# A change to a kernel

A Trainium2 kernel in raw Bass. Each change is traced through the code before it is run; then its result is given, and at the end why.

## The reference

~~~python
import numpy as np
import jax
import jax.numpy as jnp
def _softmax(x, axis=-1):
    return jax.nn.softmax(x, axis=axis)
def _gelu(x):
    return jax.nn.gelu(x, approximate=True)
def _silu(x):
    return jax.nn.silu(x)
def _sigmoid(x):
    return jax.nn.sigmoid(x)
def _layernorm(x, axis=-1, eps=1e-05):
    m = jnp.mean(x, axis=axis, keepdims=True)
    v = jnp.var(x, axis=axis, keepdims=True)
    return (x - m) / jnp.sqrt(v + eps)
def _scatter_add(tgt, idx, src, axis=0):
    return tgt.at[idx].add(src)
def _segment_sum(src, seg, n):
    return jax.ops.segment_sum(src, seg, n)
kernel_name = 'mk_prb_d1_jaxref_r4_607e33'
def setup_inputs(seed: int=0):
    np.random.seed(seed)
    _w = jnp.asarray
    def _L0_attn_setup():
        import jax, jax.numpy as jnp
        import numpy as np
        EMBED_DIM = 256
        NUM_HEADS = 16
        HEAD_DIM = EMBED_DIM // NUM_HEADS
        SCALING = HEAD_DIM ** (-0.5)
        key = jax.random.key(seed)
        k1, k2, k3, k4, k5 = jax.random.split(key, 5)
        B, S, E, H = (2, 512, EMBED_DIM, NUM_HEADS)
        x = jax.random.normal(k1, (B, S, E), dtype=jnp.float32)
        W_A = jax.random.normal(k2, (H, E), dtype=jnp.float32) * E ** (-0.5)
        W_V = jax.random.normal(k3, (E, E), dtype=jnp.float32) * E ** (-0.5)
        W_O = jax.random.normal(k4, (E, E), dtype=jnp.float32) * E ** (-0.5)
        b_O = jax.random.normal(k5, (E,), dtype=jnp.float32) * 0.01
        return {'x': x, 'W_A': W_A, 'W_V': W_V, 'W_O': W_O, 'b_O': b_O}
    _L0_attn_in = _L0_attn_setup()
    def _L0_ffn_setup():
        import jax, jax.numpy as jnp
        import numpy as np
        B, S, D, E, K = (4, 512, 256, 8, 2)
        H = 4 * D
        key = jax.random.key(seed)
        k0, k1, k2, k3 = jax.random.split(key, 4)
        x = jax.random.normal(k0, (B, S, D), dtype=jnp.float32)
        router_w = jax.random.normal(k1, (E, D), dtype=jnp.float32) * 0.02
        w1 = jax.random.normal(k2, (E, H, D), dtype=jnp.float32) * 0.02
        w2 = jax.random.normal(k3, (E, D, H), dtype=jnp.float32) * 0.02
        return {'x': x, 'router_w': router_w, 'w1': w1, 'w2': w2}
    _L0_ffn_in = _L0_ffn_setup()
    _d = {'L0_attn_x': _L0_attn_in['x'], 'L0_attn_W_A': _L0_attn_in['W_A'], 'L0_attn_W_V': _L0_attn_in['W_V'], 'L0_attn_W_O': _L0_attn_in['W_O'], 'L0_attn_b_O': _L0_attn_in['b_O'], 'L0_ffn_router_w': _L0_ffn_in['router_w'], 'L0_ffn_w1': _L0_ffn_in['w1'], 'L0_ffn_w2': _L0_ffn_in['w2']}
    _x0 = _d['L0_attn_x']
    _d['L0_attn_x'] = jax.random.normal(jax.random.fold_in(jax.random.key(seed), 1), (4, 1024, 256), dtype=_x0.dtype)
    del _x0
    return _d
def reference(L0_attn_x, L0_attn_W_A, L0_attn_W_V, L0_attn_W_O, L0_attn_b_O, L0_ffn_router_w, L0_ffn_w1, L0_ffn_w2):
    def _L0_attn_ref(x, W_A, W_V, W_O, b_O):
        import jax, jax.numpy as jnp
        import numpy as np
        EMBED_DIM = 256
        NUM_HEADS = 16
        HEAD_DIM = EMBED_DIM // NUM_HEADS
        SCALING = HEAD_DIM ** (-0.5)
        B, S, E = x.shape
        H, D = (NUM_HEADS, HEAD_DIM)
        z = jnp.einsum('bse,he->bsh', x, W_A) * SCALING
        z = jax.nn.softmax(z, axis=1)
        zp = jnp.transpose(z, (0, 2, 1))
        i = jnp.arange(S)[:, None]
        j = jnp.arange(S)[None, :]
        idx = (i - j) % S
        tril = (j <= i).astype(x.dtype)
        roll = zp[:, :, idx] * tril
        v = jnp.einsum('bse,fe->bsf', x, W_V).reshape(B, S, H, D)
        out = jnp.einsum('bhij,bjhd->bihd', roll, v).reshape(B, S, E)
        return jnp.einsum('bse,fe->bsf', out, W_O) + b_O
    def _L0_ffn_ref(x, router_w, w1, w2):
        import jax, jax.numpy as jnp
        import numpy as np
        B, S, D, E, K = (4, 512, 256, 8, 2)
        H = 4 * D
        b, s, d = x.shape
        e = router_w.shape[0]
        logits = jnp.einsum('bsd,ed->bse', x, router_w)
        probs = jax.nn.softmax(logits, axis=-1)
        topk_vals, topk_idx = jax.lax.top_k(probs, K)
        x_flat = x.reshape(b * s, d)
        vals = topk_vals.reshape(b * s, K)
        idx = topk_idx.reshape(b * s, K)
        out = jnp.zeros_like(x_flat)
        for eid in range(e):
            w = jnp.sum(jnp.where(idx == eid, vals, jnp.zeros((), x.dtype)), axis=-1)
            h = jax.nn.gelu(x_flat @ w1[eid].T, approximate=False)
            y = h @ w2[eid].T
            out = out + w[:, None] * y
        return out.reshape(b, s, d)
    x = L0_attn_x
    xn = _layernorm(x, axis=-1)
    x = x + _L0_attn_ref(xn, L0_attn_W_A, L0_attn_W_V, L0_attn_W_O, L0_attn_b_O) + _L0_ffn_ref(xn, L0_ffn_router_w, L0_ffn_w1, L0_ffn_w2)
    return x
_drawn_inputs = setup_inputs
def setup_inputs(seed=0):
    import zlib
    import numpy as np
    out = dict(_drawn_inputs(seed))
    spreads = {}
    factors = {'L0_attn_W_A': 2.862, 'L0_attn_b_O': 5.825}
    for name, (base, spread) in spreads.items():
        noise = np.random.default_rng([zlib.crc32(name.encode()), seed]).standard_normal(out[name].shape)
        drawn = base * np.exp(spread * noise) if base else spread * noise
        out[name] = jnp.asarray(drawn.astype(out[name].dtype))
    for name, factor in factors.items():
        out[name] = (out[name] * factor).astype(out[name].dtype)
    return out
~~~

## The kernel

This version passes the check below. Parts that the changes do not touch are left out, as marked.

~~~python
from contextlib import ExitStack
import concourse.bass as bass
from concourse import mybir
F32 = mybir.dt.float32
F16 = mybir.dt.float16
BF16 = mybir.dt.bfloat16
I32 = mybir.dt.int32
U32 = mybir.dt.uint32
ALU = mybir.AluOpType
ACT = mybir.ActivationFunctionType
AX = mybir.AxisListType
P = 128
B, S, D = 4, 1024, 256
NH, HD = 16, 16
NE, H = 8, 1024
TOK = B * S
NT = TOK // P
NJ = S // P
KD = D // P
KH = H // P
NP = 32
TS = 256
NTILE = (2 * TOK) // TS + NE - 1
NCOL = NTILE * TS // P
ROW = D + NE
PADROWS = 2 * P
NZ = S + P
HG = NH // NJ
NU = B * NJ
SH = 6
MAYBE = NU + NJ - SH
PC = 2
PIECE = 1024
NPIECE = NE * 4
PRE = 4
KB = 16
NBLK = 2 * NT // KB
NPAIR = NT // 2
BIG = 1e30
SCALE = float(HD) ** -0.5
EPS = 1e-5
C_ID, C_S, C_PAD, C_KEY, C_E = 0, P, P + NTILE, P + NTILE + NCOL, P + NTILE + NCOL + NE
C_F = C_E + NE
C_UT, C_ONE, C_NI = 0, P, 2 * P
C_B = 3 * P
C_TOK, C_IA, C_IR = 0, 2 * NT, 2 * NT + NCOL * KB
C_H = C_IR + P * KB
def build(nc, x, wlz, wvT, woT, b_o, w1T, w2T, const_f, const_b, const_h, zeros, out):
    x_g = x.rearrange("(b t p) d -> t p b d", p=P, t=NJ)
    x_cp = x.rearrange("(b a r) d -> b a (r d)", a=P, b=B)
    out_b = out[0:TOK, :].rearrange("(b a r) d -> b a (r d)", a=P, b=B)
    out_pair = out[0:TOK, :].rearrange("(g t p) d -> g p t d", p=P, t=2)
    w1_v = w1T.rearrange("e (k p) h -> e k p h", p=P)
    w2_v = w2T.rearrange("e (f c p) d -> e f p c d", p=P, f=2)
    with ExitStack() as ctx:
        xn_dram = nc.dram_tensor("xn_table", [TOK + PADROWS, ROW], F32).ap()
        z_dram = nc.dram_tensor("z_reversed", [B, NJ, HG, 2, NZ], BF16).ap()
        v_dram = nc.dram_tensor("v_halves", [P, 2 * NH * NJ * HD], BF16).ap()
        xn_g = xn_dram[0:TOK, :].rearrange("(b t p) d -> t p b d", p=P, t=NJ)
        xn_w8 = xn_dram[0:TOK, :].rearrange("(b t p) d -> p t b d", p=P, t=NJ)
        cursor = [16512]
        def sb(name, shape, dt, zone=None):
            size = 4 if dt in (F32, I32, U32) else 2
            for n in shape[1:]:
                size *= n
            c = cursor if zone is None else zone
            t = nc.alloc_sbuf_tensor_at(name, shape, dt, offset=c[0])
            c[0] += (size + 31) // 32 * 32
            return t
        w1_at = cursor[0]
        w1s = sb("w1s", [P, NE, 2, KD, H], BF16)
        w2_at = cursor[0]
        w2s = sb("w2s", [P, NE, KH, 2 * D], BF16)
        EXP = 2 * KD * H * 2
        xnT = sb("xnT", [P, NPAIR, 2 * D], F32, [w1_at + 4 * EXP])
        vtmp = sb("v_split3", [P, 2, NH, NJ, HD], BF16, [w1_at + 3 * EXP])
        ch = sb("const_h", [P, C_H], F16, [w1_at + 2 * EXP])
        xw = sb("x_normed", [P, NT, D], F32, [w2_at + 3 * EXP])
        zone = [w2_at + 3 * EXP]
        ohr = sb("onehot_r", [P, 2, P, KB], F16, zone)
        oha = sb("onehot_a", [P, 2, NCOL, KB], F16, zone)
        ohv = sb("onehot_v", [P, 2, NCOL, KB], F16, zone)
        ge = sb("tile_ge", [P, 2, NTILE, NE], F32, zone)
        idf = sb("list_f", [P, 2, NCOL], F32, zone)
        stage = [sb(f"w_stage{i}", [P, PIECE], F32, [w2_at + at * EXP + half * EXP // 2])
# ... lines 86 to 88 left out
        zone = [cursor[0]]
        vs = sb("v_split", [P, 3, 2, NH, NJ, HD], BF16)
        av = sb("attn_conv", [P, 3, 2, NH * HD, NJ // 2], F32, zone)
        assert zone[0] == cursor[0]
        zone = [cursor[0]]
        at = sb("attn_rows", [P, 4, D], F32, zone)
        y = sb("y", [P, 2, D], F32, zone)
        bo = sb("b_o", [P, D], F32, zone)
        xs = sb("x_sorted", [P, 2, 2, ROW], F32, zone)
        wo = sb("w_o", [P, KD, D], F32, zone)
        xT = sb("xT_split", [P, 2, KD, TS], BF16, zone)
        act = sb("gelu", [P, 2, 2 * TS], F32, zone)
        gh = sb("gelu_hi", [P, KH, TS], BF16, zone)
        gl_at = zone[0]
        gl = sb("gelu_lo", [P, KH, TS], BF16, zone)
        main_end = zone[0]
        zone = [cursor[0]]
# ... lines 106 to 109 left out
        t8 = sb("route_t8", [P, NT, NE], F32, zone)
# ... lines 111 to 123 left out
        zone = [gl_at]
# ... lines 125 to 145 left out
        tei = sb("tile_place", [P, NTILE + 1], I32)
        idt = sb("list", [P, NCOL], U32)
        g8 = sb("gate8", [P, 2, NE], F32)
        gate = sb("gate", [P, 2], F32)
        assert cursor[0] <= nc.sbuf_usable_end, (cursor[0], nc.sbuf_usable_end)
        bank = [ctx.enter_context(nc.psum_tensor(f"bank{i}", [P, 512], F32)) for i in range(4)]
        psz = ctx.enter_context(nc.psum_tensor("bank45", [P, 2, 512], F32))
        bank6 = ctx.enter_context(nc.psum_tensor("bank6", [P, 512], F32))
        bank7 = ctx.enter_context(nc.psum_tensor("bank7", [P, 512], F32))
        ps_t = (bank[0], bank[1], bank6, bank7)
        ps_lg = (bank[2], bank[3])
        ps_v = ps_t
        ps_cnt = bank[2][:, 0:2 * NE]
        ps_list = bank[2][:, P:P + NCOL]
        ps_h = [bank[0], bank[1], bank[2], bank[0]]
        ps_c = bank[3][:, 0:HG * P].rearrange("p (i c) -> p i c", c=HG * HD)
        ps_y = [psz[:, 0, 0:D], psz[:, 1, 0:D]]
        ps_x = bank6
        ps_ot, ps_o = bank7[:, 0:D], bank7[:, D:2 * D]
        ident = cf[:, C_ID:C_ID + P]
        def sems(text):
            return [ctx.enter_context(nc.semaphore(n)) for n in text.split()]
        cf_in, cb_in, ch_in, wcat_in, wv_in, wo_in, pads_out, x_out, xn_out, z_out, w8_out = sems(
            "cf_in cb_in ch_in wcat_in wv_in wo_in pads_out x_out xn_out z_out w8_out")
# ... lines 170 to 172 left out
        g_in = sems("g_in0 g_in1")
        v3_moved, acc_out = sems("v3_moved acc_out")
        consts_done, zpad_done, stats_done, aggr_done, std_done, rstd_done, coef_done, xn_done = sems(
            "consts_done zpad_done stats_done aggr_done std_done rstd_done coef_done xn_done")
# ... lines 177 to 179 left out
        ztp_done, zmax_done, zneg_done, zexp_done, zrec_done, zhi_done, zsplit_done = sems(
            "ztp_done zmax_done zneg_done zexp_done zrec_done zhi_done zsplit_done")
        route, rsub_done, route_exp, mask_done, gates_done, cnt_done, order_done = sems(
            "route rsub_done route_exp mask_done gates_done cnt_done order_done")
        cols_done, ohv_done, rows_done, listmm_done, list_done, tiles_done = sems(
            "cols_done ohv_done rows_done listmm_done list_done tiles_done")
        xtp_done, xhi_done, xlo_done, g1_done, gelu_done, glo_done, g2_done, y_done = sems(
            "xtp_done xhi_done xlo_done g1_done gelu_done glo_done g2_done y_done")
        g8_done, gate_done, conv_done, aoevac_done, aotp_done, aoT_done, wo_done, at_done = sems(
            "g8_done gate_done conv_done aoevac_done aotp_done aoT_done wo_done at_done")
        def evac_wait(eng, i):
            if i % 4 == 3:
                eng.wait_ge(evac_dve, i // 4 + 1)
            else:
                eng.wait_ge(evac_act, i - i // 4 + 1)
        def w_piece(place, q):
            if q < 2:
                return w1s[:, place, 0, q], w1s[:, place, 1, q], lambda s: s[:, :]
            half = w2s[:, place, (q - 2) * KH // 2:(q - 1) * KH // 2]
            return half[:, :, 0:D], half[:, :, D:2 * D], lambda s: s[:, :].rearrange("p (c d) -> p c d", d=D)
        def v_place(b):
            return vtmp if b == B - 1 else vs[:, b % (B - 1)]
        def acc_before(n):
            return 2 * n + min(max(n - 2, 0), NU) // 2
        def conv_at(n):
            if n < 4:
                return [PC + 2 * n, PC + 2 * n + 1]
            return [n + SH] if n + SH < NU else []
        def proj_at(n):
            if n < 4:
                return [0, 1] if n == 3 else []
            return [n - 2] if n - 2 < NU else []
        def for_tiles(eng, run):
            def units(n):
                run(n, [divmod(u, NJ) for u in conv_at(n)], [divmod(u, NJ) for u in proj_at(n)])
            for n in range(MAYBE):
                units(n)
            eng.wait_ge(tiles_done, 1)
            used = eng.value_load(tei[0:1, NTILE:NTILE + 1], min_val=2 * TOK // TS, max_val=NTILE)
            for n in range(MAYBE, NTILE):
                with eng.If(used > n):
                    units(n)
        block = ctx.enter_context(nc.Block())
        @block.sync
        def _(sp):
            def x_load(g):
                sp.dma_start(xw[:, B * g:B * (g + 1), :], x_g[g]).then_inc(x_in[g], 16)
            x_load(0)
            sp.dma_start(cf[:, :], const_f).then_inc(cf_in, 16)
            x_load(1)
            sp.dma_start(wcat[:, :, :], wlz.rearrange("(k p) n -> p k n", p=P)).then_inc(wcat_in, 16)
            for g in range(2, NJ):
                x_load(g)
            sp.dma_start(wv[:, :, :], wvT.rearrange("(k p) n -> p k n", p=P)).then_inc(wv_in, 16)
            sp.dma_start(cb[:, :], const_b).then_inc(cb_in, 16)
            sp.dma_start(ch[:, :], const_h).then_inc(ch_in, 16)
            for g in range(NJ):
                sp.wait_ge(xn_done, B * (g + 1))
                sp.dma_start(xn_g[g, :, :, 0:D], xw[:, B * g:B * (g + 1), :]).then_inc(xn_out, 16)
            sp.dma_start(xn_dram[TOK:TOK + PADROWS, :], zeros).then_inc(pads_out, 16)
            sp.dma_start(out[TOK:TOK + PADROWS, :], zeros[:, 0:D]).then_inc(pads_out, 16)
            sp.wait_ge(gates_done, 1)
            for j in range(NJ):
                sp.dma_start(xn_w8[:, j, :, D:ROW], t8[:, B * j:B * (j + 1), :]).then_inc(w8_out, 16)
            def load_piece(c):
                e = sp.value_load(e8i[0:1, 2, c // 4:c // 4 + 1], min_val=0, max_val=NE - 1)
                if c > PRE:
                    sp.wait_ge(wlo_done, c)
                _hi, _lo, view = w_piece(c // 4, c % 4)
                src = w1_v[e, c % 4] if c % 4 < 2 else w2_v[e, c % 4 - 2]
                sp.dma_start(view(stage[min(c, PRE)]), src).then_inc(stage_in[min(c, PRE)], 16)
            def toeplitz(u):
                src = z_dram[u // NJ, u % NJ]
                src = bass.AP(src.tensor, src.offset, [[1, P], [NZ, HG * 2], [1, S]])
                sp.dma_start(tz[:, u % 2].rearrange("p h l s -> p (h l) s"), src).then_inc(T_in[u % 2], 16)
            sp.wait_ge(order_done, 1)
            for c in range(PRE):
                load_piece(c)
            sp.wait_ge(zsplit_done, 1)
            for b in range(B):
                sp.dma_start(z_dram[b].rearrange("u h l s -> (u h) l s"), zhl[NP * b:NP * b + NH, :, :]
                             ).then_inc(z_out, 16)
            sp.wait_ge(z_out, 16 * B)
            for u in range(2):
                toeplitz(u)
            load_piece(PRE)
            sp.wait_ge(list_done, 1)
            sp.dma_start(wo[:, :, :], woT.rearrange("(k p) n -> p k n", p=P)).then_inc(wo_in, 16)
            sp.dma_start(bo[:, :], b_o.partition_broadcast(P)).then_inc(wo_in, 16)
            sp.wait_ge(vlo_done, NPAIR)
            sp.dma_start(v_dram[:, :], vtmp[:, :, :, :, :].rearrange("p l h j d -> p (l h j d)")
                         ).then_inc(v3_moved, 16)
            def reload(u):
                if u + 2 < NU:
                    sp.wait_ge(conv_done, u + 1)
                    toeplitz(u + 2)
            for u in range(PC):
                reload(u)
            for n in range(MAYBE):
                if 0 < n and n + PRE < NPIECE:
                    load_piece(n + PRE)
                for u in conv_at(n):
                    reload(u)
                if n == NJ + 1:
                    sp.wait_ge(aotp_done, NJ)
                    sp.wait_ge(v3_moved, 16)
                    sp.dma_start(vs[:, 0].rearrange("p l h j d -> p (l h j d)"),
                                 v_dram[:, :]).then_inc(v3_moved, 16)
        @block.gpsimd
        def _(pool):
            nc.gpsimd.memset(zhl[:, :, S:NZ], 0.0).then_inc(zpad_done, 1)
            for q in range(B):
                pool.wait_ge(x_in[2 * q + 1], 16)
                nc.gpsimd.dma_start(out_b[q], x_cp[q]).then_inc(x_out, 16)
            def gather(n):
                for m in range(2):
                    nc.gpsimd.indirect_dma_start(
                        out=xs[:, n % 2, m, :], out_offset=None, in_=xn_dram[:, :],
                        in_offset=bass.IndirectOffsetOnAxis(ap=idt[:, 2 * n + m:2 * n + m + 1], axis=0),
                    ).then_inc(g_in[n % 2], 16)
            def tile(n, convs, projs):
                ahead = acc_before(n)
                if n + 2 < NTILE:
                    pool.wait_ge(gate_done, n + 1)
                    pool.wait_ge(xtp_done, n + 1)
                    gather(n + 2)
                if projs and projs[-1][1] % 2 == 1:
                    add_rows(*projs[-1], ahead)
                    ahead = ahead + 1
                for m in range(2):
                    pool.wait_ge(y_done, 2 * n + m + 1)
                    if n == 0:
                        pool.wait_ge(x_out, 16 * B)
                    if m == 0 and n > 0:
                        pool.wait_ge(acc_out, 16 * ahead)
                    nc.gpsimd.indirect_dma_start(
                        out=out[:, :], out_offset=bass.IndirectOffsetOnAxis(
                            ap=idt[:, 2 * n + m:2 * n + m + 1], axis=0),
                        in_=y[:, m, :], in_offset=None, compute_op=ALU.add,
                    ).then_inc(acc_out, 16)
                if n >= MAYBE - 1:
                    pool.wait_ge(acc_out, 16 * acc_before(n + 1))
            def add_rows(b, j, ahead):
                pool.wait_ge(at_done, NJ * b + j + 1)
                pool.wait_ge(acc_out, 16 * ahead)
                k = (j - 1) % 4
                nc.gpsimd.dma_start(out_pair[(NJ // 2) * b + j // 2], at[:, k:k + 2, :],
                                    accum_op=ALU.add).then_inc(acc_out, 16)
            pool.wait_ge(xn_out, 16 * NJ)
            pool.wait_ge(w8_out, 16 * NJ)
            pool.wait_ge(pads_out, 32)
            pool.wait_ge(z_out, 16 * B)
            pool.wait_ge(list_done, 1)
            gather(0)
            gather(1)
            for_tiles(pool, tile)
        @block.scalar
        def _(a):
            def std_of(g):
                a.wait_ge(aggr_done, B * (g + 1))
                nc.scalar.activation(std[:, B * g:B * (g + 1)], mv[:, B * g:B * (g + 1), 1], ACT.Sqrt,
                                     bias=eps[:, :]).then_inc(std_done, 1)
            def norm(t):
                if t % B == 0:
                    a.wait_ge(coef_done, t // B + 1)
                nc.scalar.activation(xw[:, t, :], xw[:, t, :], ACT.Identity, bias=nmr[:, t:t + 1],
                                     scale=rstd[:, t:t + 1]).then_inc(xn_done, 1)
            def turned_in(i):
                if i % 4 == 3:
                    return
                a.wait_ge(tp_done, i + 1)
                nc.scalar.activation(xnT[:, i, :], ps_t[i % 4][:, :], ACT.Copy).then_inc(evac_act, 1)
            def v_hi(i):
                a.wait_ge(vmm_done, i + 1)
                b, j = i // 4, 2 * (i % 4)
                nc.scalar.activation(v_place(b)[:, 0, :, j:j + 2, :].rearrange("p h j d -> p j h d"),
                                     ps_v[i % 4].rearrange("p (j h d) -> p j h d", j=2, h=NH),
                                     ACT.Copy).then_inc(vhi_done, 1)
            def v_lo(i):
                a.wait_ge(vneg_done, i + 1)
                b, j = i // 4, 2 * (i % 4)
                nc.scalar.activation(v_place(b)[:, 1, :, j:j + 2, :].rearrange("p h j d -> p j h d"),
                                     ps_v[i % 4].rearrange("p (j h d) -> p j h d", j=2, h=NH),
                                     ACT.Copy).then_inc(vlo_done, 1)
            def split_hi(n, place, q):
                hi, _lo, view = w_piece(place, q)
                if n < 0:
                    a.wait_ge(stage_in[n + PRE], 16)
                    s = stage[n + PRE]
                else:
                    a.wait_ge(stage_in[PRE], 16 * (n + 1))
                    s = stage[PRE]
                nc.scalar.activation(hi, view(s), ACT.Copy).then_inc(whi_done, 1)
            def evacuate(u, b, j):
                a.wait_ge(conv_done, u + 1)
                dst = av[:, b % (B - 1), :, HG * HD * j:HG * HD * (j + 1), :].rearrange("p f c i -> p f i c")
                nc.scalar.activation(dst, ps_c.rearrange("p (f i) c -> p f i c", f=2),
                                     ACT.Copy).then_inc(aoevac_done, 1)
# ... lines 378 to 380 left out
            for g in range(NJ):
                for t in range(B * g, B * (g + 1)):
                    norm(t)
                if g + 1 < NJ:
                    std_of(g + 1)
                if g >= 1:
                    turned_in(2 * g - 2)
                    turned_in(2 * g - 1)
                if g == 6:
                    a.wait_ge(lg_done, NT // 2)
                    nc.scalar.activation(lgz[:, 0:NT // 2, :].rearrange("p t n -> p (t n)"), ps_lg[0][:, :],
                                         ACT.Copy).then_inc(lgA_done, 1)
            turned_in(NPAIR - 2)
            turned_in(NPAIR - 1)
            for i in range(NPAIR):
# ... lines 396 to 410 left out
                                         scale=zst[:, 3:4]).then_inc(zhi_done, 1)
                if i >= NPAIR - PRE:
                    c = i - (NPAIR - PRE)
                    split_hi(c - PRE, 0, c)
            v_lo(NPAIR - 1)
            nc.scalar.activation(warm[:, :], eps[:, :], ACT.Gelu)
            def x_hi(n):
                a.wait_ge(xtp_done, n + 1)
                nc.scalar.activation(xT[:, 0].rearrange("p k n -> p (k n)"), ps_x[:, :],
                                     ACT.Copy).then_inc(xhi_done, 1)
            def turned(b, j):
                a.wait_ge(aotp_done, NJ * b + j + 1)
                nc.scalar.activation(aoT[:, :, ::-1], ps_ot.rearrange("p (k n) -> p k n", k=KD),
                                     ACT.Copy).then_inc(aoT_done, 1)
            def tile(n, convs, projs):
                for q in range(4):
                    a.wait_ge(g1_done, 4 * n + q + 1)
                    if n > 0 or q >= 2:
                        a.wait_ge(glo_done, 4 * n + q - 1)
                    nc.scalar.activation(act[:, q % 2, :], ps_h[q][:, :], ACT.Gelu)
                    nc.scalar.activation(gh[:, 2 * q:2 * q + 2, :].rearrange("p c n -> p (c n)"), ps_h[q][:, :],
                                         ACT.Gelu).then_inc(gelu_done, 1)
                if len(convs) == 2:
                    evacuate(NJ * convs[0][0] + convs[0][1], *convs[0])
                if n + 1 < NTILE:
                    x_hi(n + 1)
                if projs:
                    turned(*projs[0])
                if convs:
                    evacuate(NJ * convs[-1][0] + convs[-1][1], *convs[-1])
                if len(projs) == 2:
                    turned(*projs[1])
                if n + PRE < NPIECE:
                    split_hi(n, *divmod(n + PRE, 4))
            x_hi(0)
            for u in range(PC):
                evacuate(u, 0, u)
            a.wait_ge(xn_out, 16 * NJ)
            for_tiles(a, tile)
        @block.tensor
        def _(pe):
            def turn(i):
                pe.wait_ge(xn_done, 2 * i + 2)
                if i >= 4:
                    evac_wait(pe, i - 4)
# ... lines 456 to 481 left out
            def minus_hi(i):
                b, j = i // 4, 2 * (i % 4)
                pe.wait_ge(vhi_done, i + 1)
                nc.tensor.matmul(ps_v[i % 4].rearrange("p (j h d) -> p j h d", j=2, h=NH), cb[:, C_NI:C_NI + P],
                                 v_place(b)[:, 0, :, j:j + 2, :].rearrange("p h j d -> p j h d"),
                                 start=False, stop=True, skip_group_check=True).then_inc(vneg_done, 1)
# ... lines 488 to 532 left out
            def convolve(u, b, j):
                pe.wait_ge(T_in[j % 2], 16 * (NJ // 2 * b + j // 2) + 16)
                if b == B - 1 and j == 0:
                    pe.wait_ge(v3_moved, 32)
                if u > 0:
                    pe.wait_ge(aoevac_done, u)
                for h in range(HG):
                    for k in range(NJ):
                        for tl, vl in ((0, 0), (0, 1), (1, 0)):
                            v = vs[:, b % (B - 1), vl, HG * j + h, 0:NJ - k, :]
                            ins = nc.tensor.matmul(ps_c[:, k:NJ, h * HD:(h + 1) * HD],
                                                   tz[:, j % 2, h, tl, (NJ - 1 - k) * P:(NJ - k) * P],
                                                   v,
                                                   start=(k == 0 and tl + vl == 0),
                                                   stop=(k == NJ - 1 and tl == 1), skip_group_check=True)
                ins.then_inc(conv_done, 1)
            def x_turn(n):
                pe.wait_ge(g_in[n % 2], 32 * (n // 2) + 32)
                if n > 0:
                    pe.wait_ge(xlo_done, n)
                for k in range(KD):
                    for m in range(2):
                        ins = nc.tensor.transpose(ps_x[:, k * TS + m * P:k * TS + (m + 1) * P],
                                                  xs[:, n % 2, m, k * P:(k + 1) * P], ident)
                ins.then_inc(xtp_done, 1)
            def turn_out(b, j):
                if j == 0:
                    pe.wait_ge(aoevac_done, NJ * b + NJ)
                if b + j > 0:
                    pe.wait_ge(at_done, NJ * b + j)
                for c in range(KD):
                    ins = nc.tensor.transpose(ps_ot[:, c * P:(c + 1) * P],
                                              av[:, b % (B - 1), j // 4, c * P:(c + 1) * P, j % 4], ident)
                ins.then_inc(aotp_done, 1)
            def project_out(b, j):
                pe.wait_ge(aoT_done, NJ * b + j + 1)
                for c in range(KD):
                    ins = nc.tensor.matmul(ps_o, aoT[:, c, :], wo[:, c, :], start=(c == 0), stop=(c == KD - 1))
                ins.then_inc(wo_done, 1)
            def tile(n, convs, projs):
                e = pe.value_load(tei[0:1, n:n + 1], min_val=0, max_val=NE - 1)
                pe.wait_ge(xlo_done, n + 1)
                split = 4 * (n // 4)
                if n < NPIECE:
                    pe.wait_ge(wlo_done, split + 2)
                for q in range(4):
                    if q == 3:
                        pe.wait_ge(gelu_done, 4 * n + 1)
                    elif n > 0:
                        pe.wait_ge(gelu_done, 4 * n if q == 0 else 4 * n + q - 3)
                    for c in (2 * q, 2 * q + 1):
                        o = ps_h[q][:, (c % 2) * TS:(c % 2 + 1) * TS]
                        for k in range(KD):
                            for wl, xl in ((0, 0), (0, 1), (1, 0)):
                                ins = nc.tensor.matmul(o, w1s[:, e, wl, k, c * P:(c + 1) * P], xT[:, xl, k, :],
                                                       start=(k == 0 and wl + xl == 0),
                                                       stop=(k == KD - 1 and wl == 1))
                    ins.then_inc(g1_done, 1)
                if len(convs) == 2:
                    convolve(NJ * convs[0][0] + convs[0][1], *convs[0])
                if n + 1 < NTILE:
                    x_turn(n + 1)
                if n == 3:
                    pe.wait_ge(wo_in, 32)
                if projs:
                    turn_out(*projs[0])
                if convs:
                    convolve(NJ * convs[-1][0] + convs[-1][1], *convs[-1])
                if projs and convs:
                    project_out(*projs[0])
                if len(projs) == 2:
                    turn_out(*projs[1])
                if n < NPIECE:
                    pe.wait_ge(wlo_done, split + 4)
                for m in range(2):
                    if n > 0:
                        pe.wait_ge(y_done, 2 * n + m - 1)
                    for c in range(KH):
                        if m == 0 and c % 2 == 0:
                            pe.wait_ge(glo_done, 4 * n + c // 2 + 1)
                        hi, lo = gh[:, c, m * P:(m + 1) * P], gl[:, c, m * P:(m + 1) * P]
                        nc.tensor.matmul(ps_y[m], hi, w2s[:, e, c, D:2 * D], start=(c == 0), stop=False)
                        nc.tensor.matmul(ps_y[m], hi, w2s[:, e, c, 0:D], start=False, stop=False)
                        ins = nc.tensor.matmul(ps_y[m], lo, w2s[:, e, c, 0:D], start=False, stop=(c == KH - 1))
                    ins.then_inc(g2_done, 1)
                    if m == 0 and projs and (len(projs) == 2 or not convs):
                        project_out(*projs[-1])
            convolve(0, 0, 0)
            pe.wait_ge(vlo_done, NPAIR)
            x_turn(0)
            convolve(1, 0, 1)
            pe.wait_ge(tiles_done, 1)
            for_tiles(pe, tile)
        @block.vector
        def _(v):
            nc.vector.memset(eps[:, :], EPS).then_inc(consts_done, 1)
# ... lines 629 to 632 left out
            def stats(t):
                if t % B == 0:
                    v.wait_ge(x_in[t // B], 16)
                nc.vector.bn_stats(st[:, t % NJ, :], xw[:, t, :]).then_inc(stats_done, 1)
            def aggr(t):
                v.wait_ge(stats_done, t + 1)
                nc.vector.bn_aggr(mv[:, t, :], st[:, t % NJ, :]).then_inc(aggr_done, 1)
            def coefs(g):
                lo, hi = B * g, B * (g + 1)
                v.wait_ge(std_done, g + 1)
                nc.vector.reciprocal(rstd[:, lo:hi], std[:, lo:hi]).then_inc(rstd_done, 1)
                v.wait_ge(rstd_done, g + 1)
                nc.vector.scalar_tensor_tensor(nmr[:, lo:hi], mv[:, lo:hi, 0], -1.0, rstd[:, lo:hi],
                                               ALU.mult, ALU.mult).then_inc(coef_done, 1)
            def turned_in(i):
                v.wait_ge(tp_done, i + 1)
                nc.vector.tensor_copy(xnT[:, i, :], ps_t[i % 4][:, :]).then_inc(evac_dve, 1)
            for t in range(NT):
                stats(t)
                if t >= 1:
                    aggr(t - 1)
                if t % B == 1 and t > B:
                    coefs(t // B - 1)
                if t % NJ == NJ - 1 and t > NJ:
                    turned_in(4 * (t // NJ) - 1)
            aggr(NT - 1)
            coefs(NJ - 1)
            turned_in(NPAIR - 1)
            v.wait_ge(lg_done, NT)
            nc.vector.tensor_copy(lgz[:, NT // 2:NT, :].rearrange("p t n -> p (t n)"), ps_lg[1][:, :]
                                  ).then_inc(lgB_done, 1)
            done = [0]
            def step(ins):
                done[0] += 1
                ins.then_inc(route, 1)
                v.wait_ge(route, done[0])
            def wide(col):
                return col.unsqueeze(2).to_broadcast([P, NT, NE])
# ... lines 671 to 675 left out
            def flat(z):
                return z[:, :, :].rearrange("p a b -> p (a b)")
# ... lines 678 to 773 left out
            step(nc.vector.tensor_reduce(tef[:, NTILE:NTILE + 1], e[0], AX.X, ALU.add))
            nc.vector.tensor_copy(tei[:, :], tef[:, :]).then_inc(tiles_done, 1)
            def split_lo(n, place, q):
                hi, lo, view = w_piece(place, q)
                v.wait_ge(whi_done, n + PRE + 1)
                s = stage[n + PRE] if n < 0 else stage[PRE]
                nc.vector.tensor_tensor(lo, view(s), hi, ALU.subtract).then_inc(wlo_done, 1)
            def x_lo(n):
                v.wait_ge(xhi_done, n + 1)
                nc.vector.tensor_tensor(xT[:, 1].rearrange("p k n -> p (k n)"), ps_x[:, :],
                                        xT[:, 0].rearrange("p k n -> p (k n)"), ALU.subtract).then_inc(xlo_done, 1)
            def gates(n):
                v.wait_ge(g_in[n % 2], 32 * (n // 2) + 32)
                nc.vector.tensor_tensor(g8[:, :, :], xs[:, n % 2, :, D:ROW],
                                        teoh[:, n:n + 1, :].to_broadcast([P, 2, NE]),
                                        ALU.mult).then_inc(g8_done, 1)
                v.wait_ge(g8_done, n + 1)
                nc.vector.tensor_reduce(gate[:, :], g8[:, :, :], AX.X, ALU.add).then_inc(gate_done, 1)
            def rows(b, j):
                v.wait_ge(wo_done, NJ * b + j + 1)
                nc.vector.tensor_tensor(at[:, j % 4, :], ps_o, bo[:, :], ALU.add).then_inc(at_done, 1)
            def tile(n, convs, projs):
                for q in range(4):
                    v.wait_ge(gelu_done, 4 * n + q + 1)
                    nc.vector.tensor_tensor(gl[:, 2 * q:2 * q + 2, :].rearrange("p c n -> p (c n)"),
                                            act[:, q % 2, :],
                                            gh[:, 2 * q:2 * q + 2, :].rearrange("p c n -> p (c n)"),
                                            ALU.subtract).then_inc(glo_done, 1)
                more = n + 1 < NTILE
                if more:
                    x_lo(n + 1)
                if n == 3:
                    v.wait_ge(wo_in, 32)
                if projs and convs:
                    rows(*projs[0])
                if n + PRE < NPIECE:
                    split_lo(n, *divmod(n + PRE, 4))
                for m in range(2):
                    v.wait_ge(g2_done, 2 * n + m + 1)
                    if n > 0:
                        v.wait_ge(acc_out, 16 * acc_before(n))
                    nc.vector.tensor_scalar(y[:, m, :], ps_y[m], gate[:, m:m + 1], None,
                                            ALU.mult).then_inc(y_done, 1)
                    if m == 0 and projs and (len(projs) == 2 or not convs):
                        rows(*projs[-1])
                if more:
                    gates(n + 1)
            for q in range(PRE):
                split_lo(q - PRE, 0, q)
            x_lo(0)
            gates(0)
            for_tiles(v, tile)
def kernel(**inputs):
    import numpy as np
    import ml_dtypes
    import concourse.bacc as bacc
    from concourse import mybir as mb
    from concourse.bass_utils import run_bass_kernel_spmd as run
    cf = np.zeros((P, C_F), np.float32)
    cf[:, C_ID:C_ID + P] = np.eye(P)
    cf[:, C_S:C_S + NTILE] = np.arange(NTILE)
    cf[:, C_PAD:C_PAD + NCOL] = TOK // 2 + (np.arange(NCOL) % 2)[None, :] * P + np.arange(P)[:, None]
    cf[:, C_KEY:C_KEY + NE] = NE - 1 - np.arange(NE)
    cf[:, C_E:C_E + NE] = np.arange(NE)
    cb = np.zeros((P, C_B), np.float32)
    cb[:, C_UT:C_UT + P] = np.triu(np.ones((P, P)), 1)
    cb[:, C_ONE:C_ONE + P] = 1
    cb[:, C_NI:C_NI + P] = -np.eye(P)
    cb = cb.astype(ml_dtypes.bfloat16)
    tok = np.arange(NT) % B * S + np.arange(NT) // B * P
    tok = tok[None, :] + np.arange(P)[:, None] - TOK // 2
    ch = np.zeros((P, C_H), np.float16)
    ch[:, C_TOK:C_TOK + 2 * NT] = np.repeat(tok + (tok >= 0), 2, axis=1)
    ch[:, C_IA:C_IA + NCOL * KB] = np.repeat(np.arange(NCOL), KB)
    ch[:, C_IR:C_IR + P * KB] = np.repeat(np.arange(P) + 1, KB)
    def laid(a, *order):
        a = np.asarray(a)
        return np.ascontiguousarray(a.transpose(order) if order else a)
    wlz = np.zeros((D, NP), np.float32)
    wlz[:, 0:NH] = laid(inputs["L0_attn_W_A"], 1, 0)
    wlz[:, NH:NH + NE] = laid(inputs["L0_ffn_router_w"], 1, 0)
    arrays = {
        "x": laid(inputs["L0_attn_x"]).reshape(TOK, D),
        "wlz": wlz,
        "wvT": laid(inputs["L0_attn_W_V"], 1, 0),
        "woT": laid(inputs["L0_attn_W_O"], 1, 0),
        "b_o": laid(inputs["L0_attn_b_O"]),
        "w1T": laid(inputs["L0_ffn_w1"], 0, 2, 1),
        "w2T": laid(inputs["L0_ffn_w2"], 0, 2, 1),
        "const_f": cf,
        "const_b": cb,
        "const_h": ch,
        "zeros": np.zeros((PADROWS, ROW), np.float32),
    }
    nc = bacc.Bacc("TRN2", target_bir_lowering=False, num_devices=1)
    args = [nc.dram_tensor(n, a.shape, mb.dt.from_np(a.dtype), kind="ExternalInput").ap() for n, a in arrays.items()]
    args.append(nc.dram_tensor("out", (TOK + PADROWS, D), F32, kind="ExternalOutput").ap())
    build(nc, *args)
    r = run(nc, [arrays], core_ids=[0])
    return r.results[0]["out"][0:TOK].reshape(B, S, D)
~~~

## The check

Each version is built for the chip and then run in the instruction-level simulator with its race detector on. The run must end, and the outputs must be finite and agree with the reference within bounds. A version can fail by a data race, a semaphore race, a deadlock, NaN or inf, wrong values, a read of memory that it has not written, or a refusal by the build. The simulator fills memory that was never written with NaN and refuses most reads of bytes that still belong to an earlier tile. The race detector takes semaphore waits and drains, with what follows from them, as order. Queue order serves between TensorE's matmuls and transposes, except in the row-tile case below; on another engine it does not order a compute instruction's write after an earlier compute instruction's read, whatever the distance. It also counts as data races, when nothing orders them, two engines on one PSUM bank and 32-partition quadrant, reads included; two matmuls from different row tiles of one tiling mode into one bank and quadrant; and two Pool instructions in which different Q7 cores both read or both write the same 16 partitions, the cores being counted from each operand's start partition. A wait on an engine's compute instruction covers its earlier compute instructions. Most reads of SBUF or PSUM bytes last written under another tensor's name are refused, padding included.

## Change 1, to the kernel above

~~~diff
--- before.py
+++ after.py
@@ -22,7 +22,7 @@
 TS = 256
 NTILE = (2 * TOK) // TS + NE - 1
 NCOL = NTILE * TS // P
-ROW = D + NE
+ROW = 2 * D + 2 * NE
 PADROWS = 2 * P
 NZ = S + P
 HG = NH // NJ
@@ -53,7 +53,7 @@
     w1_v = w1T.rearrange("e (k p) h -> e k p h", p=P)
     w2_v = w2T.rearrange("e (f c p) d -> e f p c d", p=P, f=2)
     with ExitStack() as ctx:
-        xn_dram = nc.dram_tensor("xn_table", [TOK + PADROWS, ROW], F32).ap()
+        xn_dram = nc.dram_tensor("xn_table", [TOK + PADROWS, ROW], BF16).ap()
         z_dram = nc.dram_tensor("z_reversed", [B, NJ, HG, 2, NZ], BF16).ap()
         v_dram = nc.dram_tensor("v_halves", [P, 2 * NH * NJ * HD], BF16).ap()
         xn_g = xn_dram[0:TOK, :].rearrange("(b t p) d -> t p b d", p=P, t=NJ)
@@ -76,6 +76,7 @@
         vtmp = sb("v_split3", [P, 2, NH, NJ, HD], BF16, [w1_at + 3 * EXP])
         ch = sb("const_h", [P, C_H], F16, [w1_at + 2 * EXP])
         xw = sb("x_normed", [P, NT, D], F32, [w2_at + 3 * EXP])
+        xh = [sb(f"x_halves{i}", [P, NT // 2, 2, D], BF16, [at]) for i, at in enumerate((w1_at, w2_at))]
         zone = [w2_at + 3 * EXP]
         ohr = sb("onehot_r", [P, 2, P, KB], F16, zone)
         oha = sb("onehot_a", [P, 2, NCOL, KB], F16, zone)
@@ -94,7 +95,7 @@
         at = sb("attn_rows", [P, 4, D], F32, zone)
         y = sb("y", [P, 2, D], F32, zone)
         bo = sb("b_o", [P, D], F32, zone)
-        xs = sb("x_sorted", [P, 2, 2, ROW], F32, zone)
+        xs = sb("x_sorted", [P, 2, 2, ROW], BF16, zone)
         wo = sb("w_o", [P, KD, D], F32, zone)
         xT = sb("xT_split", [P, 2, KD, TS], BF16, zone)
         act = sb("gelu", [P, 2, 2 * TS], F32, zone)
@@ -160,7 +161,6 @@
         ps_h = [bank[0], bank[1], bank[2], bank[0]]
         ps_c = bank[3][:, 0:HG * P].rearrange("p (i c) -> p i c", c=HG * HD)
         ps_y = [psz[:, 0, 0:D], psz[:, 1, 0:D]]
-        ps_x = bank6
         ps_ot, ps_o = bank7[:, 0:D], bank7[:, D:2 * D]
         ident = cf[:, C_ID:C_ID + P]
         def sems(text):
@@ -183,8 +183,8 @@
             "route rsub_done route_exp mask_done gates_done cnt_done order_done")
         cols_done, ohv_done, rows_done, listmm_done, list_done, tiles_done = sems(
             "cols_done ohv_done rows_done listmm_done list_done tiles_done")
-        xtp_done, xhi_done, xlo_done, g1_done, gelu_done, glo_done, g2_done, y_done = sems(
-            "xtp_done xhi_done xlo_done g1_done gelu_done glo_done g2_done y_done")
+        xT_in, hl_hi, hl_done, g1_done, gelu_done, glo_done, g2_done, y_done = sems(
+            "xT_in hl_hi hl_done g1_done gelu_done glo_done g2_done y_done")
         g8_done, gate_done, conv_done, aoevac_done, aotp_done, aoT_done, wo_done, at_done = sems(
             "g8_done gate_done conv_done aoevac_done aotp_done aoT_done wo_done at_done")
         def evac_wait(eng, i):
@@ -234,13 +234,14 @@
             sp.dma_start(cb[:, :], const_b).then_inc(cb_in, 16)
             sp.dma_start(ch[:, :], const_h).then_inc(ch_in, 16)
             for g in range(NJ):
-                sp.wait_ge(xn_done, B * (g + 1))
-                sp.dma_start(xn_g[g, :, :, 0:D], xw[:, B * g:B * (g + 1), :]).then_inc(xn_out, 16)
-            sp.dma_start(xn_dram[TOK:TOK + PADROWS, :], zeros).then_inc(pads_out, 16)
+                sp.wait_ge(hl_done, g + 1)
+                k = B * (g % (NJ // 2))
+                sp.dma_start(xn_g[g, :, :, 0:2 * D], xh[2 * g // NJ][:, k:k + B].rearrange("p t l d -> p t (l d)")).then_inc(xn_out, 16)
+            sp.dma_start(xn_dram[TOK:TOK + PADROWS, :], zeros.bitcast(BF16)).then_inc(pads_out, 16)
             sp.dma_start(out[TOK:TOK + PADROWS, :], zeros[:, 0:D]).then_inc(pads_out, 16)
             sp.wait_ge(gates_done, 1)
             for j in range(NJ):
-                sp.dma_start(xn_w8[:, j, :, D:ROW], t8[:, B * j:B * (j + 1), :]).then_inc(w8_out, 16)
+                sp.dma_start(xn_w8[:, j, :, 2 * D:ROW], t8[:, B * j:B * (j + 1), :].bitcast(BF16)).then_inc(w8_out, 16)
             def load_piece(c):
                 e = sp.value_load(e8i[0:1, 2, c // 4:c // 4 + 1], min_val=0, max_val=NE - 1)
                 if c > PRE:
@@ -252,6 +253,13 @@
                 src = z_dram[u // NJ, u % NJ]
                 src = bass.AP(src.tensor, src.offset, [[1, P], [NZ, HG * 2], [1, S]])
                 sp.dma_start(tz[:, u % 2].rearrange("p h l s -> p (h l) s"), src).then_inc(T_in[u % 2], 16)
+            def x_turn(n):
+                sp.wait_ge(g_in[n % 2], 32 * (n // 2) + 32)
+                if n > 0:
+                    sp.wait_ge(g1_done, 4 * n)
+                for m in range(2):
+                    sp.dma_start(xT[:, :, :, m * P:(m + 1) * P].rearrange("p l k n -> p (l k) n"),
+                                 xs[:, n % 2, m, 0:2 * D], transpose=True).then_inc(xT_in, 16)
             sp.wait_ge(order_done, 1)
             for c in range(PRE):
                 load_piece(c)
@@ -264,6 +272,7 @@
                 toeplitz(u)
             load_piece(PRE)
             sp.wait_ge(list_done, 1)
+            x_turn(0)
             sp.dma_start(wo[:, :, :], woT.rearrange("(k p) n -> p k n", p=P)).then_inc(wo_in, 16)
             sp.dma_start(bo[:, :], b_o.partition_broadcast(P)).then_inc(wo_in, 16)
             sp.wait_ge(vlo_done, NPAIR)
@@ -278,6 +287,7 @@
             for n in range(MAYBE):
                 if 0 < n and n + PRE < NPIECE:
                     load_piece(n + PRE)
+                x_turn(n + 1)
                 for u in conv_at(n):
                     reload(u)
                 if n == NJ + 1:
@@ -285,6 +295,11 @@
                     sp.wait_ge(v3_moved, 16)
                     sp.dma_start(vs[:, 0].rearrange("p l h j d -> p (l h j d)"),
                                  v_dram[:, :]).then_inc(v3_moved, 16)
+            sp.wait_ge(tiles_done, 1)
+            used = sp.value_load(tei[0:1, NTILE:NTILE + 1], min_val=2 * TOK // TS, max_val=NTILE)
+            for n in range(MAYBE, NTILE - 1):
+                with sp.If(used > n):
+                    x_turn(n + 1)
         @block.gpsimd
         def _(pool):
             nc.gpsimd.memset(zhl[:, :, S:NZ], 0.0).then_inc(zpad_done, 1)
@@ -301,7 +316,7 @@
                 ahead = acc_before(n)
                 if n + 2 < NTILE:
                     pool.wait_ge(gate_done, n + 1)
-                    pool.wait_ge(xtp_done, n + 1)
+                    pool.wait_ge(xT_in, 32 * (n + 1))
                     gather(n + 2)
                 if projs and projs[-1][1] % 2 == 1:
                     add_rows(*projs[-1], ahead)
@@ -344,6 +359,11 @@
                     a.wait_ge(coef_done, t // B + 1)
                 nc.scalar.activation(xw[:, t, :], xw[:, t, :], ACT.Identity, bias=nmr[:, t:t + 1],
                                      scale=rstd[:, t:t + 1]).then_inc(xn_done, 1)
+            def halves_hi(g):
+                k = B * (g % (NJ // 2))
+                a.wait_ge(xn_done, B * (g + 1))
+                nc.scalar.activation(xh[2 * g // NJ][:, k:k + B, 0, :], xw[:, B * g:B * (g + 1), :],
+                                     ACT.Copy).then_inc(hl_hi, 1)
             def turned_in(i):
                 if i % 4 == 3:
                     return
@@ -386,6 +406,7 @@
                 if g >= 1:
                     turned_in(2 * g - 2)
                     turned_in(2 * g - 1)
+                halves_hi(g)
                 if g == 6:
                     a.wait_ge(lg_done, NT // 2)
                     nc.scalar.activation(lgz[:, 0:NT // 2, :].rearrange("p t n -> p (t n)"), ps_lg[0][:, :],
@@ -414,10 +435,6 @@
                     split_hi(c - PRE, 0, c)
             v_lo(NPAIR - 1)
             nc.scalar.activation(warm[:, :], eps[:, :], ACT.Gelu)
-            def x_hi(n):
-                a.wait_ge(xtp_done, n + 1)
-                nc.scalar.activation(xT[:, 0].rearrange("p k n -> p (k n)"), ps_x[:, :],
-                                     ACT.Copy).then_inc(xhi_done, 1)
             def turned(b, j):
                 a.wait_ge(aotp_done, NJ * b + j + 1)
                 nc.scalar.activation(aoT[:, :, ::-1], ps_ot.rearrange("p (k n) -> p k n", k=KD),
@@ -432,8 +449,6 @@
                                          ACT.Gelu).then_inc(gelu_done, 1)
                 if len(convs) == 2:
                     evacuate(NJ * convs[0][0] + convs[0][1], *convs[0])
-                if n + 1 < NTILE:
-                    x_hi(n + 1)
                 if projs:
                     turned(*projs[0])
                 if convs:
@@ -442,7 +457,6 @@
                     turned(*projs[1])
                 if n + PRE < NPIECE:
                     split_hi(n, *divmod(n + PRE, 4))
-            x_hi(0)
             for u in range(PC):
                 evacuate(u, 0, u)
             a.wait_ge(xn_out, 16 * NJ)
@@ -546,15 +560,6 @@
                                                    start=(k == 0 and tl + vl == 0),
                                                    stop=(k == NJ - 1 and tl == 1), skip_group_check=True)
                 ins.then_inc(conv_done, 1)
-            def x_turn(n):
-                pe.wait_ge(g_in[n % 2], 32 * (n // 2) + 32)
-                if n > 0:
-                    pe.wait_ge(xlo_done, n)
-                for k in range(KD):
-                    for m in range(2):
-                        ins = nc.tensor.transpose(ps_x[:, k * TS + m * P:k * TS + (m + 1) * P],
-                                                  xs[:, n % 2, m, k * P:(k + 1) * P], ident)
-                ins.then_inc(xtp_done, 1)
             def turn_out(b, j):
                 if j == 0:
                     pe.wait_ge(aoevac_done, NJ * b + NJ)
@@ -571,7 +576,7 @@
                 ins.then_inc(wo_done, 1)
             def tile(n, convs, projs):
                 e = pe.value_load(tei[0:1, n:n + 1], min_val=0, max_val=NE - 1)
-                pe.wait_ge(xlo_done, n + 1)
+                pe.wait_ge(xT_in, 32 * (n + 1))
                 split = 4 * (n // 4)
                 if n < NPIECE:
                     pe.wait_ge(wlo_done, split + 2)
@@ -590,8 +595,6 @@
                     ins.then_inc(g1_done, 1)
                 if len(convs) == 2:
                     convolve(NJ * convs[0][0] + convs[0][1], *convs[0])
-                if n + 1 < NTILE:
-                    x_turn(n + 1)
                 if n == 3:
                     pe.wait_ge(wo_in, 32)
                 if projs:
@@ -619,7 +622,6 @@
                         project_out(*projs[-1])
             convolve(0, 0, 0)
             pe.wait_ge(vlo_done, NPAIR)
-            x_turn(0)
             convolve(1, 0, 1)
             pe.wait_ge(tiles_done, 1)
             for_tiles(pe, tile)
@@ -644,6 +646,12 @@
                 v.wait_ge(rstd_done, g + 1)
                 nc.vector.scalar_tensor_tensor(nmr[:, lo:hi], mv[:, lo:hi, 0], -1.0, rstd[:, lo:hi],
                                                ALU.mult, ALU.mult).then_inc(coef_done, 1)
+            def halves_lo(g):
+                k = B * (g % (NJ // 2))
+                half = xh[2 * g // NJ]
+                v.wait_ge(hl_hi, g + 1)
+                nc.vector.tensor_tensor(half[:, k:k + B, 1, :], xw[:, B * g:B * (g + 1), :], half[:, k:k + B, 0, :],
+                                        ALU.subtract).then_inc(hl_done, 1)
             def turned_in(i):
                 v.wait_ge(tp_done, i + 1)
                 nc.vector.tensor_copy(xnT[:, i, :], ps_t[i % 4][:, :]).then_inc(evac_dve, 1)
@@ -655,8 +663,12 @@
                     coefs(t // B - 1)
                 if t % NJ == NJ - 1 and t > NJ:
                     turned_in(4 * (t // NJ) - 1)
+                if t % B == 3 and t >= 3 * B:
+                    halves_lo(t // B - 3)
             aggr(NT - 1)
             coefs(NJ - 1)
+            for g in range(NJ - 3, NJ):
+                halves_lo(g)
             turned_in(NPAIR - 1)
             v.wait_ge(lg_done, NT)
             nc.vector.tensor_copy(lgz[:, NT // 2:NT, :].rearrange("p t n -> p (t n)"), ps_lg[1][:, :]
@@ -778,13 +790,9 @@
                 v.wait_ge(whi_done, n + PRE + 1)
                 s = stage[n + PRE] if n < 0 else stage[PRE]
                 nc.vector.tensor_tensor(lo, view(s), hi, ALU.subtract).then_inc(wlo_done, 1)
-            def x_lo(n):
-                v.wait_ge(xhi_done, n + 1)
-                nc.vector.tensor_tensor(xT[:, 1].rearrange("p k n -> p (k n)"), ps_x[:, :],
-                                        xT[:, 0].rearrange("p k n -> p (k n)"), ALU.subtract).then_inc(xlo_done, 1)
             def gates(n):
                 v.wait_ge(g_in[n % 2], 32 * (n // 2) + 32)
-                nc.vector.tensor_tensor(g8[:, :, :], xs[:, n % 2, :, D:ROW],
+                nc.vector.tensor_tensor(g8[:, :, :], xs[:, n % 2, :, 2 * D:ROW].bitcast(F32),
                                         teoh[:, n:n + 1, :].to_broadcast([P, 2, NE]),
                                         ALU.mult).then_inc(g8_done, 1)
                 v.wait_ge(g8_done, n + 1)
@@ -800,8 +808,6 @@
                                             gh[:, 2 * q:2 * q + 2, :].rearrange("p c n -> p (c n)"),
                                             ALU.subtract).then_inc(glo_done, 1)
                 more = n + 1 < NTILE
-                if more:
-                    x_lo(n + 1)
                 if n == 3:
                     v.wait_ge(wo_in, 32)
                 if projs and convs:
@@ -820,7 +826,6 @@
                     gates(n + 1)
             for q in range(PRE):
                 split_lo(q - PRE, 0, q)
-            x_lo(0)
             gates(0)
             for_tiles(v, tile)
 def kernel(**inputs):
@@ -863,7 +868,7 @@
         "const_f": cf,
         "const_b": cb,
         "const_h": ch,
-        "zeros": np.zeros((PADROWS, ROW), np.float32),
+        "zeros": np.zeros((PADROWS, ROW // 2), np.float32),
     }
     nc = bacc.Bacc("TRN2", target_bir_lowering=False, num_devices=1)
     args = [nc.dram_tensor(n, a.shape, mb.dt.from_np(a.dtype), kind="ExternalInput").ap() for n, a in arrays.items()]
~~~

### Trace

1. The hunks in order.
 - `ROW` 264 to 528; `xn_table` and `x_sorted` become BF16.
 - New `x_halves0/1` at `w1_at` and `w2_at`.
 - `ps_x` and the xtp/xhi/xlo semaphores go; `xT_in`, `hl_hi` and `hl_done` arrive.
 - SP stores `xh` instead of `xw`, and gate columns through bitcasts.
 - SP gains `x_turn`, a DMA transpose of `xs` into `xT`, plus a conditional tail.
 - Pool waits on `xT_in`.
 - ACT gains `halves_hi` and loses `x_hi`; PE loses `x_turn`; Vector gains `halves_lo` and loses `x_lo`.
 - `gates` reads a float32 view; `zeros` gets ROW//2 columns.

2. Do the row formats agree? A table row is 512 bf16 halves plus 16 bf16 slots, which hold 8 float32 gates: 1056 bytes, as before (264*4). `xs` stays 2*2*528*2 = 4224 bytes, so later offsets do not move. `xs[:, n % 2, :, 2 * D:ROW].bitcast(F32)` starts 1024 bytes into a row, a multiple of 4, and gives [P,2,8]. `zeros` is [256,264] float32, so its bitcast is [256,528]; `zeros[:, 0:D]` still fits. The formats agree.

3. Are the halves computed from finished data? For g=0, `halves_hi(0)` waits `xn_done` 4 and writes `xh[0][:, 0:4, 0, :]`. `halves_lo(0)` runs at t=15 and waits `hl_hi` 1. For g=4 it runs at t=31, after `turned_in(11)`, with k=0 in `xh[1]`. For g=5,6,7 it runs after `coefs(7)`. ACT never waits on `hl_done`. `halves_hi(7)` needs pairs 12 and 13 turned, and the Vector evacuation of pair 11 they may need lies at t=31, earlier. No cycle. Hi plus lo is the same split as before, taken before the transpose, so the values hold.

4. Is the transpose legal and laid out rightly? The source is [128,512] bf16 and the row start 1056*m is a multiple of 32. The dtype is 2 bytes, the destination is SBUF, and the queue is SP. The Trainium skill's DMA page requires exactly these and allows only one transposing stream in flight at a time; all transposes here come from SP. Columns are ordered (l, k, p), and `"p l k n -> p (l k) n"` merges strides 512 and 256 cleanly into [P,4,128]. That matches `xT[:, l, k, :]`.

5. Semaphore `xT_in`: `x_turn(n)` adds 32. `x_turn(n+1)` waits `g1_done` 4(n+1), which PE produces only after its own wait for `xT_in` 32(n+1). The two turns therefore never overlap, and neither the PE nor the Pool wait can be met by a later turn. Overwriting `xT` is covered by the same `g1_done`. `gather(n+2)` waits `xT_in` 32(n+1) and `gate_done` n+1, so both readers of the `xs` slot are done.

6. Does SP deadlock? At n=0: `x_turn(1)` needs gather(1), issued at the start, and `g1_done` 4. Tile 0 gets that far with `xT_in` 32. Then reload(2) and reload(3) wait for the convolutions of tile 0, which use T(2) and T(3) from the earlier reload(0) and reload(1). Middle, n=10: `load_piece(14)` needs `wlo_done` 14 from tile 9, and `x_turn(11)` needs gather(11) from Pool tile 9. MAYBE is 34, so the last unconditional one is `x_turn(34)`, gather(34) coming from tile 32. In the tail n=34..37, `used > n` means tile n ran; gather(n+1) came from tile n-1. For used=35, `x_turn(35)` uses gather(35) from unconditional tile 33. Closed.

7. What did the removed waits carry? Vector's rewrite of `gate` still follows its `g8_done` wait, which covers the earlier reads. `g8` is rewritten after `gelu_done`, and ACT had waited `glo_done`, which covers the last reduce. `gh` is protected by `g1_done`, which covers the previous tile's second matmuls. These close.

8. Who overwrites `xh`, and after what? EXP is 8192 bytes. Each `xh` is 16*2*256*2 = 16384 bytes, so places 0 and 1 of `w1s` and of `w2s`. SP's reads, `sp.dma_start(xn_g[g...], xh[...]).then_inc(xn_out, 16)`, finish only when `xn_out` counts them. Place 0 of `w1s` holds the blocks of g=0,1; place 0 of `w2s` those of g=4,5.

9. The first writers of place 0 are `split_hi(c - PRE, 0, c)` for i=12..15. `split_hi(-4, 0, 0)` writes 2048 bytes at `w1_at`, which are tiles k=0,1 of `xh[0]`. Its printed wait is `a.wait_ge(stage_in[n + PRE], 16)`. The stage load was issued after `sp.wait_ge(order_done, 1)`; SP has no wait on `xn_out` anywhere. ACT's `a.wait_ge(xn_out, 16 * NJ)` stands after this, just before `for_tiles`. In the old version it sufficed, since the stored source was `xw` in places 3 to 6 of `w2s`, untouched by these four pieces.

10. Could another chain supply it? SP's later loads share its queue with the stores, and by the Trainium skill's DMA page a later descriptor's completion on one SDMA engine's queue shows that an earlier one has finished reading; that may supply it, though the page tells authors to wait on the completion semaphore. Vector must wait for `xn_out` before `onehot_r` is laid over old `xw` bytes, and that wait lies in omitted lines. The one-hots need positions that follow from counts, and `order_done` looks earlier. A route through PE (list_block before values 12) would also be in omitted lines. No printed wait on `xn_out` closes it.

11. `split_lo(-4..-1)` writes the lo halves after all routing on Vector, where the one-hot wait probably covers it. The first four stages sit in `w2s` places whose numbers are omitted; if place 1 is among them, a stage DMA overwrites `xh[1]` of g=6,7 with the same missing wait.

12. A second moved write: `x_turn(0)` writes `xT` after `list_done` and `g_in`. Formerly ACT's write came after PE's `pe.wait_ge(vlo_done, NPAIR)`. `xT` lies 13440 bytes above the shared cursor, over routing scratch whose layout is omitted. `xs` and `wo` beside it are already written after `list_done`, so this is only a lesser risk.

13. Weighing: layout, values, transposes, counts and the tail hold. The open access is `split_hi` of the first expert over `xh` bytes that the `xn_out` DMAs read, with the only printed ACT wait on `xn_out` coming too late. The forecast is a data race there, met before any tile runs. The doubt is that omitted lines could order it.

Verdict before the run: it fails with a data race (chance of passing: 41 in 100).

### Result

The version produced NaN or inf.

~~~text
NonfiniteError: route_t8_83 has 5 nan elements, 0.06103515625%
~~~

## Trying a fix

The message counts 5 NaN in `route_t8_83`: 5 over 0.06103515625% is 8192 elements, the size of `t8[:, B * j:B * (j + 1), :].bitcast(BF16)`, 128*4*8 float32 gates seen as bf16 pairs. The low half of a finite gate is arbitrary mantissa bits, and some spell a bf16 NaN or inf. The change's BF16 `xn_table` set this off. The gather would read the same bits, so mending one store is too little. A repair can carry gates as float32 throughout. A float32 table and `xs` do: two packed halves make a finite float32 when the upper one is finite, and only the transpose needs a BF16 view. Step 9's missing `xn_out` wait is mended too, on SP before the weight loads, which lead to every write over `xh`.

~~~diff
--- before.py
+++ after.py
@@ -23,5 +23,5 @@
 NTILE = (2 * TOK) // TS + NE - 1
 NCOL = NTILE * TS // P
-ROW = 2 * D + 2 * NE
+ROW = D + NE
 PADROWS = 2 * P
 NZ = S + P
@@ -54,5 +54,5 @@
     w2_v = w2T.rearrange("e (f c p) d -> e f p c d", p=P, f=2)
     with ExitStack() as ctx:
-        xn_dram = nc.dram_tensor("xn_table", [TOK + PADROWS, ROW], BF16).ap()
+        xn_dram = nc.dram_tensor("xn_table", [TOK + PADROWS, ROW], F32).ap()
         z_dram = nc.dram_tensor("z_reversed", [B, NJ, HG, 2, NZ], BF16).ap()
         v_dram = nc.dram_tensor("v_halves", [P, 2 * NH * NJ * HD], BF16).ap()
@@ -96,5 +96,5 @@
         y = sb("y", [P, 2, D], F32, zone)
         bo = sb("b_o", [P, D], F32, zone)
-        xs = sb("x_sorted", [P, 2, 2, ROW], BF16, zone)
+        xs = sb("x_sorted", [P, 2, 2, ROW], F32, zone)
         wo = sb("w_o", [P, KD, D], F32, zone)
         xT = sb("xT_split", [P, 2, KD, TS], BF16, zone)
@@ -237,10 +237,10 @@
                 sp.wait_ge(hl_done, g + 1)
                 k = B * (g % (NJ // 2))
-                sp.dma_start(xn_g[g, :, :, 0:2 * D], xh[2 * g // NJ][:, k:k + B].rearrange("p t l d -> p t (l d)")).then_inc(xn_out, 16)
-            sp.dma_start(xn_dram[TOK:TOK + PADROWS, :], zeros.bitcast(BF16)).then_inc(pads_out, 16)
+                sp.dma_start(xn_g[g, :, :, 0:D], xh[2 * g // NJ][:, k:k + B].rearrange("p t l d -> p t (l d)").bitcast(F32)).then_inc(xn_out, 16)
+            sp.dma_start(xn_dram[TOK:TOK + PADROWS, :], zeros).then_inc(pads_out, 16)
             sp.dma_start(out[TOK:TOK + PADROWS, :], zeros[:, 0:D]).then_inc(pads_out, 16)
             sp.wait_ge(gates_done, 1)
             for j in range(NJ):
-                sp.dma_start(xn_w8[:, j, :, 2 * D:ROW], t8[:, B * j:B * (j + 1), :].bitcast(BF16)).then_inc(w8_out, 16)
+                sp.dma_start(xn_w8[:, j, :, D:ROW], t8[:, B * j:B * (j + 1), :]).then_inc(w8_out, 16)
             def load_piece(c):
                 e = sp.value_load(e8i[0:1, 2, c // 4:c // 4 + 1], min_val=0, max_val=NE - 1)
@@ -260,6 +260,7 @@
                 for m in range(2):
                     sp.dma_start(xT[:, :, :, m * P:(m + 1) * P].rearrange("p l k n -> p (l k) n"),
-                                 xs[:, n % 2, m, 0:2 * D], transpose=True).then_inc(xT_in, 16)
+                                 xs[:, n % 2, m, 0:D].bitcast(BF16), transpose=True).then_inc(xT_in, 16)
             sp.wait_ge(order_done, 1)
+            sp.wait_ge(xn_out, 16 * NJ)
             for c in range(PRE):
                 load_piece(c)
@@ -793,5 +794,5 @@
             def gates(n):
                 v.wait_ge(g_in[n % 2], 32 * (n // 2) + 32)
-                nc.vector.tensor_tensor(g8[:, :, :], xs[:, n % 2, :, 2 * D:ROW].bitcast(F32),
+                nc.vector.tensor_tensor(g8[:, :, :], xs[:, n % 2, :, D:ROW],
                                         teoh[:, n:n + 1, :].to_broadcast([P, 2, NE]),
                                         ALU.mult).then_inc(g8_done, 1)
@@ -869,5 +870,5 @@
         "const_b": cb,
         "const_h": ch,
-        "zeros": np.zeros((PADROWS, ROW // 2), np.float32),
+        "zeros": np.zeros((PADROWS, ROW), np.float32),
     }
     nc = bacc.Bacc("TRN2", target_bir_lowering=False, num_devices=1)
~~~

Gates are read only as float32, and packed halves are finite as float32, so the NaN should go. Rows stay 1056 bytes and every offset stays. The `xn_out` wait needs only `hl_done` 8, which depends on no weight load, so it closes no cycle. The new risk is the two bitcasts of sliced views. `x_turn(0)`, which no longer follows `vlo_done`, may still race with scratch under `xT` in left-out lines. Chance of passing: 66 in 100.

The patched version failed with a semaphore race.

~~~text
SemaphoreRace: The program ends on core 0 but no engine of the core is ordered after these semaphore increments. Wait for each on core 0 before the program ends (a plain Pool drain also waits for Pool's own DMAs):
  semaphore $170 xT_in: SP (I-885) (incremented it to 1104), SP (I-886) (incremented it to 1120)
~~~

### A second try, on top of the first

The NaN is gone, and the run reaches the end of the program; another fault that it hid now shows. `xT_in` grows by 32 a turn, so 1104 and 1120 are the two halves of the 35th turn, `x_turn(34)`, which SP issues unconditionally at n=33. Tile n on PE waits for 32*(n+1), as does Pool before `gather(n + 2)`. The ending is that of `used` = 34: tile 33 waits for 1088, no tile 34 runs, and nobody waits for 1120. The change's prefetch set it off. The conditional tail has the same slip for its last turn when `used` is 35 to 38. A repair has to wait for the full count of the last issued turn. SP knows it: 32*(MAYBE+1) after the fixed loop, 32*(n+2) in each branch.

~~~diff
--- before.py
+++ after.py
@@ -297,4 +297,5 @@
                     sp.dma_start(vs[:, 0].rearrange("p l h j d -> p (l h j d)"),
                                  v_dram[:, :]).then_inc(v3_moved, 16)
+            sp.wait_ge(xT_in, 32 * (MAYBE + 1))
             sp.wait_ge(tiles_done, 1)
             used = sp.value_load(tei[0:1, NTILE:NTILE + 1], min_val=2 * TOK // TS, max_val=NTILE)
@@ -302,4 +303,5 @@
                 with sp.If(used > n):
                     x_turn(n + 1)
+                    sp.wait_ge(xT_in, 32 * (n + 2))
         @block.gpsimd
         def _(pool):
~~~

MAYBE is 34, so the new wait is for 1120, exactly what turns 0 to 34 add; in the tail 32*(n+2) counts turns 0 to n+1. Both waits follow SP's own issued transposes, which nothing else holds back, so no cycle arises. The message names only `xT_in`. What remains is a check that may come after this one, such as the comparison of values through the transposed layout. Chance of passing: 86 in 100.

The patched version passed the check.

The run confirms that the NaN and the unwaited transposes are gone for the check; no chip run was made. Both repairs only quiet the check: the F32 views move the same bytes, and the added tail waits change no value. The transposition stays on the DMA queue. "Step 9's missing `xn_out` wait" was a guess: left-out lines may already order those accesses. That wait may order more than is needed. The second try names `used` = 34, but the message shows only that tile 34 did not run; 32 and 33, which `min_val` allows, end the same way. In such a run no conditional branch is taken, so the waits inside the branches were not exercised.

## Why change 1 failed

The deciding rule comes from the first message: the checker judges a copied operand in the dtype of the view through which it is read. The old kernel was protected because it moved the gates as F32 on both sides. By the Trainium skill's DMA page a plain copy is a memcpy and, a float32r destination aside, a cast needs differing dtypes; the failing store had BF16 on both sides, so its bytes were the right ones.

The second rule comes from the second message: a DMA's completion increment must be ordered before the program ends, even when no tile uses the prefetched data. The old prefetch was protected because its increments came from PE's transposes, not from a DMA. After PE's `x_turn(n + 1)`, ACT's `x_hi(n + 1)` waited for it in the same tile, and Vector's `x_lo(n + 1)` waited for that. The change left the wait to the next tile, which may not run.

On a chip. Only the checker objects to this; by the code and the pages no harm to the result on a chip follows (not run).

On a chip. Only the checker objects to this; by the code and the pages no harm to the result on a chip follows (not run).

The trace in hindsight. Step 2 went wrong. It closed with "The formats agree." after checking sizes, offsets and alignment, but not whether the pieces are finite as bfloat16. The printed `.bitcast(BF16)` on float32 `t8`, with the check's clause on NaN, would have raised the question before the run.

Steps 5 and 6 missed the second fault. Step 5 asked whether a wait could be met too early, and step 6 whether each turn could start; "Closed." covered no turn after the last tile. Asking who waits for the last issued turn would have found it. Step 13 repeated both misses when it said that the values and the tail hold.

Steps 9 and 13 put the forecast on `split_hi` overwriting `xh` before `xn_out`. No run reported that race, and the patched version adds a wait there, so its pass does not show whether left-out lines already gave the order. The lesser risk in step 12 was left as it stood, and the patched version passed the race detector.

To carry over. When float32 data is packed into a 16-bit table through a bitcast, check what the low halves mean in the new dtype: as bfloat16 they can be NaN and trip a finite check even in a byte copy. When a prefetch moves to a DMA, check also who waits for the last one if the loop ends early.
